# A change to a kernel

A Trainium2 kernel in raw Bass. Each change is traced through the code before it is run; then its result is given, and at the end why.

## The inputs

From the reference program:

~~~python
kernel_name = 'mk_xattn_ffn_d1_seqx_r4_2b2fab'
~~~

The reference program's inputs, by name, type and shape:

~~~text
x: float32 [16, 128, 256]
ctx_1024: float32 [16, 128, 256]
mask_Bx1x1xS2_ik0: int32 [16, 1, 1, 128]
mask_1x1xSxS2_ik0: int32 [1, 1, 128, 128]
L0_xattn_Wq: float32 [256, 256]
L0_xattn_bq: float32 [256]
L0_xattn_Wk: float32 [256, 256]
L0_xattn_bk: float32 [256]
L0_xattn_Wv: float32 [256, 256]
L0_xattn_bv: float32 [256]
L0_ffn_Ws1: float32 [256, 1024]
L0_ffn_bs1: float32 [1024]
L0_ffn_Ws2: float32 [512, 256]
L0_ffn_bs2: float32 [256]
L0_ffn_We1: float32 [12, 256, 1536]
L0_ffn_be1: float32 [12, 1536]
L0_ffn_We2: float32 [12, 768, 256]
L0_ffn_be2: float32 [12, 256]
L0_ffn_Wr: float32 [256, 12]
L0_ffn_br: float32 [12]
~~~

## The kernel

This version passes the check below. Parts that the changes do not touch are left out, as marked.

~~~python
import concourse.bass as bass
from concourse import mybir
P = 128
B, S, D = 16, 128, 256
H, HD = 16, 16
N = B * S
PAIRS = B // 2
E = 12
HR, HS = 3 * D, 2 * D
KC = D // P
TAU = 1.5
EPS = 1e-5
FILL = -1e30
TILES = N // P
SLOTS = (2 * N + (P - 1) * E + (E - 2)) // P
RING = 3
# ... lines 17 to 19 left out
VW = 2 * HD
ROWS = E + 2
BW = 2 * HR + D
SHARED_ROW, V_ROW = E, E + 1
C_ID, C_UP = 0, P
# ... lines 25 to 31 left out
def build(nc, x_d, ctx_d, pad_d, sub_d, wq_d, wk_d, wv_d, bq_d, bk_d, bias_d, ws1_d, ws2_d, w1_d,
# ... lines 33 to 36 left out
    vec, act, pool, pe_ = nc.vector, nc.scalar, nc.gpsimd, nc.tensor
    xn2_dram = nc.dram_tensor("xn2_dram", (N, D), f32, kind="Internal").ap()
    rows_in = nc.dram_tensor("rows_in", (SLOTS * P, D), f32, kind="Internal").ap()
# ... lines 40 to 47 left out
    def put(name, shape, dt, where=at):
        t = nc.alloc_sbuf_tensor_at(name, shape, dt, offset=where[0])
        offset_of[name] = where[0]
        where[0] += (size(shape, dt) + 31) // 32 * 32
        return t
# ... lines 53 to 55 left out
    bias_tab = put("bias_tab", [2 * ROWS, BW], f32r)
# ... lines 57 to 59 left out
    sel_v = put("sel_v", [2 * ROWS, P], f32r)
# ... lines 61 to 63 left out
    wr = put("wr", [P, KC, E], f32)
    br = put("br", [P, E], f32)
    logits = put("logits", [P, TILES, E], f32)
    xrow = put("xrow", [P, D], f32)
# ... lines 68 to 81 left out
    tab_ring = put("tab_ring", [P, SLOTS], i32)
# ... lines 83 to 100 left out
    xn2p = put("xn2p", [P, 2, D], f32, own)
    cbuf = put("cbuf", [P, 2, D], f32, own)
# ... lines 103 to 110 left out
    aTh = [put(f"aTh{i}", [P, KC, 256], f32r, low) for i in range(2)]
    aTl = [put(f"aTl{i}", [P, KC, 256], f32r, low) for i in range(2)]
# ... lines 113 to 115 left out
    v_sb = [put(f"v_sb{i}", [P, 2, H, VW], f32, low) for i in range(2)]
    prob = [put(f"prob{i}", [P, 2, 4, P], f32, low) for i in range(2)]
    probT = put("probT", [P, 2, 4, P], f32, low)
    assert low[0] <= ring_at + 2 * SLOT_W * 4, low[0] - ring_at - 2 * SLOT_W * 4
    wk1 = [work_at[0]]
    xn1 = put("xn1", [P, 2, D], f32, wk1)
    att = put("att", [P, D], f32, wk1)
    rden = put("rden", [P, H], f32, wk1)
    nmax = put("nmax", [P, 2, 4], f32, wk1)
    bqs = put("bqs", [P, 4], f32, wk1)
    bqc = put("bqc", [P, 4], f32, wk1)
# ... lines 127 to 133 stand in the diff
    pro = [offset_of["stage1"]]
    wq_raw = put("wq_raw", [P, KC, 512], f32, pro)
    wk_raw = put("wk_raw", [P, KC, 512], f32, pro)
    wv_raw = put("wv_raw", [P, KC, D], f32, pro)
# ... lines 138 to 161 left out
    slot_r = put("slot_r", [P, SLOTS], f32, rt)
    assert rt[0] <= nc.sbuf_top
    ga = [ring_at]
    gath = put("gath", [P, TILES, 2, D], f32, ga)
    ident = const[:, C_ID:C_ID + P]
    ps_s = nc.alloc_psum_tensor("ps_s", [P, 4, 512], f32)
# ... lines 168 to 173 stand in the diff
        "const_in", "x_in", "x_rest_in", "ctx_in", "wq_in", "wk_in", "wv_in"))
    bias_in, mask_in, misc_in, zero_out, shared_in = map(sem, (
# ... lines 176 to 178 left out
    scores_ready, shifted, maxed, exp_done, pt_ready, pt_copied, pv_done, normed = map(sem, (
        "scores_ready", "shifted", "maxed", "exp_done", "pt_ready", "pt_copied", "pv_done", "normed"))
    ot_copied, ot_ready = sem("ot_copied"), sem("ot_ready")
    xb_ready, xb_hi, xb_free, ln1_var, ln1_rs, ln2_var, ln2_rs, xn1_ready, xn2_ready, xn2_saved = map(sem, (
# ... lines 183 to 189 left out
    xrow_in, xt_ready, xt_hi, xt_lo = map(sem, ("xrow_in", "xt_ready", "xt_hi", "xt_lo"))
# ... lines 191 to 196 left out
    y_ready, y_done, y_out, sel_up_ready, sel_down_ready = map(sem, (
        "y_ready", "y_done", "y_out", "sel_up_ready", "sel_down_ready"))
    raw1_in, raw2_in, conv_hi, converted = map(sem, ("raw1_in", "raw2_in", "conv_hi", "converted"))
    gathered = [sem(f"gathered{t}") for t in range(TILES)]
    combined, stored = sem("combined"), sem("stored")
    PLAN = [["cT", "v"], ["xT", "k0"], ["r", "k1", "q0"], ["l", "q1"]]
    PROJ = [s for unit in PLAN for s in unit if s not in "rl"]
    HI = [s for s in PROJ if s != "v"]
    def steps(n, first, last):
        return [s for s in PLAN[n] if (s not in "rl" or not first) and (s in "rl" or not last)]
    def before(p, n, k, first, last):
        base = len(PROJ) if first else 9 * p + 5
        return base + sum(len(steps(m, first, last)) for m in range(n)) + k
    def index_of(s, p, first, last):
        n = [s in unit for unit in PLAN].index(True)
# ... lines 212 to 220 left out
    UNITS = 4 * PAIRS
    PAIR_STEPS_END = 9 * (PAIRS - 1) + 5 + 2
    block = nc.Block()
    with block:
        @block.sync
        def _(sp):
            sp.dma_start(const[:, :], const_d).then_inc(const_in, 16)
            sp.dma_start(x_all[:, 0:4 * D].rearrange("p (t d) -> p t d", d=D),
                         x_d[0:4 * P, :].rearrange("(t p) d -> p t d", p=P)).then_inc(x_in, 16)
            sp.dma_start(cbuf[:, :, :], ctx_d[0:2 * P, :].rearrange("(t p) d -> p t d", p=P)).then_inc(ctx_in, 16)
# ... lines 231 to 243 left out
            sp.wait_ge(xb_ready, PROJ.index("cT") + 1)
            load_ctx(1)
            def save_xn2(q):
                sp.wait_ge(xn2_ready, q + 1)
                sp.dma_start(xn2_all[:, bass.ds(q * 2 * D, 2 * D)], xn2p[:, :, :].rearrange("p t d -> p (t d)")).then_inc(xn2_saved, 16)
                sp.dma_start(xn2_dram[bass.ds(q * 2 * P, 2 * P), :].rearrange("(t p) d -> p t d", p=P),
                             xn2p[:, :, :]).then_inc(xn2_saved, 16)
            def pair(p, par, first, last):
                if not last:
                    sp.wait_ge(xb_ready, index_of("cT", p, first, last) + 1)
# ... lines 254 to 257 left out
            with sp.Fori(0, (PAIRS - 4) // 2) as i:
                pair(i * 2 + 1, 1, False, False)
                pair(i * 2 + 2, 0, False, False)
            pair(PAIRS - 3, 1, False, False)
# ... lines 262 to 287 stand in the diff
            sp.wait_ge(stored, 16 * TILES)
        @block.tensor
        def _(pe):
            def transposes(dst, src, n):
                for c in range(KC):
                    for b in range(n):
# ... lines 294 to 307 stand in the diff
                        cols = slice((2 * int(s[1]) + gg) * P, (2 * int(s[1]) + gg + 1) * P)
# ... lines 309 to 315 stand in the diff
                    for b in range(2):
# ... lines 317 to 337 stand in the diff
                b, u = n // 2, n % 2
                U = p * 4 + n
                if not (isinstance(p, int) and p == 0 and n < 2):
                    pe.wait_ge(shifted, U - 1)
                for jj in range(2):
                    j = 2 * u + jj
                    pe_.matmul(ps_s[:, j, :].rearrange("p (g t) -> p g t", g=4), ident_b[:, :],
                               mask_b[:, bass.ds(p * 2 + b, 1), :].broadcast_to([P, 4, P]), start=True, stop=False)
                for jj in range(2):
                    j = 2 * u + jj
                    for g in range(4):
                        for k in (k_hi, k_lo):
                            last = pe_.matmul(ps_s[:, j, g * P:(g + 1) * P],
                                              q_st[par][32 * j:32 * j + 32, g, b * P:(b + 1) * P],
# ... lines 352 to 376 stand in the diff
                for g in range(4):
                    last = pe_.transpose(ps_o[:, g * P:(g + 1) * P], outT[:, g * P:(g + 1) * P], ident)
                last.then_inc(ot_ready, 1)
            pe.wait_ge(consts_ready, 1)
# ... lines 381 to 387 stand in the diff
                for n in range(4):
# ... lines 389 to 412 stand in the diff
                full = 2 * (HR if routed else HS)
                if u == 0:
# ... lines 415 to 417 left out
                if not (isinstance(t, int) and t == 0):
# ... lines 419 to 433 left out
            def hid_transposes(t, u, routed):
                nch = (HR if routed else HS) // 2 // P
                pe.wait_ge(hid_done[u], t + 1)
                if not (isinstance(t, int) and t == 0):
                    pe.wait_ge(ht_lo[u], t)
                for c in range(nch):
                    last = pe_.transpose(ps_t[:, u, c * P:(c + 1) * P], hid[u][:, c * P:(c + 1) * P], ident)
                last.then_inc(ht_ready[u], 1)
            def x_transposes(t):
                pe.wait_ge(xrow_in, (t + 1) * 16)
                if not (isinstance(t, int) and t == 0):
                    pe.wait_ge(xt_lo, t)
                for c in range(KC):
                    last = pe_.transpose(ps_x[:, c * P:(c + 1) * P], xrow[:, c * P:(c + 1) * P], ident)
                last.then_inc(xt_ready, 1)
            def down(t, s, routed, place):
                nch = (HR if routed else HS) // 2 // P
                w1 = W1R if routed else W1S
                w2 = W2R if routed else W2S
                pe.wait_ge(ht_lo[0], t + 1)
                pe.wait_ge(ht_lo[1], t + 1)
                if routed:
                    pe.wait_ge(sel_down_ready, s + 1)
                if not (isinstance(t, int) and t == 0):
                    pe.wait_ge(y_done, t)
                n = 0
                for u in range(2):
                    for c in range(nch):
                        for h, off in ((hTh, 2 * w1), (hTh, 2 * w1 + w2), (hTl, 2 * w1)):
                            a = off + (u * nch + c) * D
                            pe_.matmul(ps_o[:, 0:D], h[u][:, c, :], weights(place, a, D), start=n == 0, stop=False)
                            n += 1
                sel = sel_down if routed else sel_s
                lo_col = 2 * HR if routed else 2 * HS
                pe_.matmul(ps_o[:, 0:D], sel[:, :], bias_tab[:, lo_col:lo_col + D], start=False, stop=True)\
                    .then_inc(y_ready, 1)
# ... lines 470 to 476 left out
            for j in range(TILES):
                last = pe_.matmul(ps_o[:, TILES * E:(TILES + 1) * E], ones_b[:, :], chosen[:, j, :],
                                  start=j == 0, stop=j == TILES - 1)
            last.then_inc(ranks_ready, 1)
            pe.wait_ge(rows_ready, 1)
            pe.wait_ge(xb_free, PAIR_STEPS_END + 2)
# ... lines 483 to 521 stand in the diff
        def _(sc):
            sc.dma_start(bias_raw[:, :], bias_d).then_inc(bias_in, 16)
            sc.dma_start(pad_b[:, :], pad_d.partition_broadcast(P)).then_inc(mask_in, 16)
            sc.dma_start(sub_b[:, :], sub_d).then_inc(mask_in, 16)
            sc.dma_start(bqs[:, :], bq_d).then_inc(misc_in, 16)
            sc.dma_start(bks[:, :], bk_d).then_inc(misc_in, 16)
            sc.dma_start(wr[:, :, :], wr_d.rearrange("(c p) n -> p c n", p=P)).then_inc(misc_in, 16)
            sc.dma_start(br[:, :], br_d.partition_broadcast(P)).then_inc(misc_in, 16)
            sc.wait_ge(zero_ready, 1)
            sc.dma_start(rows_in.rearrange("(s p) d -> p s d", p=P),
                         y_row[:, :].rearrange("p (o d) -> p o d", o=1).broadcast_to([P, SLOTS, D])).then_inc(zero_out, 16)
            sc.wait_ge(wq_in, 16)
            act.activation(wqh[:, :, :], wq_raw[:, :, :], ACT.Identity).then_inc(w_hi, 1)
            sc.wait_ge(wk_in, 16)
            act.activation(wkh[:, :, :], wk_raw[:, :, :], ACT.Identity).then_inc(w_hi, 1)
            sc.wait_ge(wv_in, 16)
# ... lines 538 to 601 stand in the diff
                half_w = (HR if routed else HS) // 2
                sc.wait_ge(up_ready[u], t + 1)
                if not (isinstance(t, int) and t == 0):
                    sc.wait_ge(hid_done[u], t)
                act.activation(gel[u][:, 0:half_w], ps_s[:, 2 * u + 1, 0:half_w], ACT.Gelu)\
                    .then_inc(gelu_done[u], 1)
            def hid_hi(t, u, routed):
                nch = (HR if routed else HS) // 2 // P
                sc.wait_ge(ht_ready[u], t + 1)
                if not (isinstance(t, int) and t == 0):
                    sc.wait_ge(y_ready, t)
                act.activation(hTh[u][:, 0:nch, :], ps_t[:, u, 0:nch * P].rearrange("p (c n) -> p c n", c=nch),
                               ACT.Identity).then_inc(ht_hi[u], 1)
            def x_hi(t):
                sc.wait_ge(xt_ready, t + 1)
                if not (isinstance(t, int) and t == 0):
                    sc.wait_ge(up_ready[1], t)
                act.activation(xTh[:, :, :], ps_x[:, 0:D].rearrange("p (c n) -> p c n", c=KC), ACT.Identity)\
                    .then_inc(xt_hi, 1)
            def pick_up(s):
                if not (isinstance(s, int) and s == 0):
                    sc.wait_ge(up_ready[1], s + TILES)
                act.activation(sel_up[:, :], sel_ind[:, bass.ds(s, 1)].broadcast_to([2 * ROWS, P]), ACT.Identity)\
                    .then_inc(sel_up_ready, 1)
            def pick_down(s):
                if not (isinstance(s, int) and s == 0):
# ... lines 628 to 659 stand in the diff
            def chain(ins):
                own_steps[0] += 1
# ... lines 662 to 667 left out
            for par in range(2):
                vec.memset(v_sb[par][:, :, :, HD:VW], 0.0).then_inc(mstep, 1)
# ... lines 670 to 687 left out
            def ln1_stats(pp):
                for b in range(2):
                    vec.bn_stats(bn1[:, b, :], x_all[:, bass.ds((pp * 2 + b) * D, D)]).then_inc(ln1_bn, 1)
                ve.wait_ge(ln1_bn, pp * 2 + 2)
# ... lines 692 to 695 left out
            def ln1_apply(pp):
                ve.wait_ge(ln1_rs, pp + 1)
                for b in range(2):
                    last = vec.tensor_scalar(xn1[:, b, :], x_all[:, bass.ds((pp * 2 + b) * D, D)], mv1[:, b, 0:1],
                                             rs1[:, b:b + 1], ALU.subtract, ALU.mult)
# ... lines 701 to 703 left out
            for n, (lo, raw, hi) in enumerate(((wql, wq_raw, wqh), (wkl, wk_raw, wkh), (wvl, wv_raw, wvh))):
                ve.wait_ge(w_hi, n + 1)
# ... lines 706 to 737 stand in the diff
                    ln1_apply(1)
            ve.wait_ge(mask_in, 32)
# ... lines 740 to 748 left out
            vec.tensor_scalar(mask_b[:, :, :], keep[:, :, :], -FILL, FILL, ALU.mult, ALU.add).then_inc(masks_ready, 1)
            ve.wait_ge(x_rest_in, 16)
            def softmax_shift(U, n):
                u = n % 2
                ve.wait_ge(scores_ready, U + 1)
                src = ps_s[:, 2 * u:2 * u + 2, :].rearrange("p j (g t) -> p j g t", g=4)
                if not (isinstance(U, int) and U == 0):
                    ve.wait_ge(shifted, U)
# ... lines 757 to 763 stand in the diff
            def norm(p, b):
                ve.wait_ge(ot_ready, p * 2 + b + 1)
                o = ps_o[:, :].rearrange("p (h d) -> p h d", d=VW)
# ... lines 767 to 773 left out
                vec.tensor_tensor(xs, xs, att[:, :], ALU.add).then_inc(normed, 1)
# ... lines 775 to 783 left out
            def ln2_apply(q):
# ... lines 785 to 787 left out
                for b in range(2):
                    last = vec.tensor_scalar(xn2p[:, b, :], x_all[:, bass.ds((q * 2 + b) * D, D)], mv2[:, b, 0:1],
                                             rs2[:, b:b + 1], ALU.subtract, ALU.mult)
                last.then_inc(xn2_ready, 1)
            def pair(p, par, first, last):
                for n in range(4):
# ... lines 794 to 803 stand in the diff
                        ln2_apply(p - 1)
                    if n == 1 and not last and not (isinstance(p, int) and p + 2 >= PAIRS):
# ... lines 806 to 808 left out
                    if n == 3 and not last and not (isinstance(p, int) and p + 2 >= PAIRS):
                        ve.wait_ge(xb_ready, index_of("xT", p, first, last) + 1)
                        ln1_apply(p + 2)
# ... lines 812 to 818 stand in the diff
                return a.rearrange("p (t o) -> p t o", o=1).broadcast_to(three)
            rank = const[:, C_RANK:C_RANK + E].rearrange("p (o e) -> p o e", o=1).broadcast_to(three)
            ve.wait_ge(xb_free, PAIR_STEPS_END + 2)
            chain(vec.tensor_scalar(lg[:, :, :], logits[:, :, :], 1.0 / TAU, None, ALU.mult))
# ... lines 823 to 830 left out
            vec.tensor_tensor(ex[:, :], top[:, 1, :], top[:, 0, :], ALU.subtract).then_inc(gap_ready, 1)
            vec.tensor_tensor(chosen[:, :, :], pick1[:, :, :], pick2[:, :, :], ALU.add).then_inc(chosen_ready, 1)
# ... lines 833 to 875 left out
            def hid_lo(t, u, routed):
                nch = (HR if routed else HS) // 2 // P
                ve.wait_ge(ht_hi[u], t + 1)
                vec.tensor_tensor(hTl[u][:, 0:nch, :], ps_t[:, u, 0:nch * P].rearrange("p (c n) -> p c n", c=nch),
                                  hTh[u][:, 0:nch, :].bitcast(f32), ALU.subtract).then_inc(ht_lo[u], 1)
            def x_lo(t):
                ve.wait_ge(xt_hi, t + 1)
                vec.tensor_tensor(xTl[:, :, :], ps_x[:, 0:D].rearrange("p (c n) -> p c n", c=KC),
                                  xTh[:, :, :].bitcast(f32), ALU.subtract).then_inc(xt_lo, 1)
            def y_copy(t, s, routed):
                ve.wait_ge(y_ready, t + 1)
                if routed:
                    if not (isinstance(s, int) and s == 0):
                        ve.wait_ge(y_out, 16 * s)
                    vec.tensor_copy(y_row[:, :], ps_o[:, 0:D]).then_inc(y_done, 1)
# ... lines 891 to 918 stand in the diff
                ve.wait_ge(gathered[t], 32)
                a = x_all[:, t * D:(t + 1) * D]
                for k in range(2):
                    vec.scalar_tensor_tensor(a, gath[:, t, k, :], w_top[:, k, t:t + 1], a, ALU.mult, ALU.add)\
# ... lines 923 to 925 left out
        def _(gp):
            def rstd(var_sem, out_sem, mv, ve_t, rs_t, q, step_sem):
                gp.wait_ge(var_sem, q + 1)
                pool.tensor_tensor(ve_t[:, :], mv[:, :, 1], eps[:, :], ALU.add).then_inc(step_sem, 1)
                gp.wait_ge(step_sem, q + 1)
                pool.tensor_tensor(rs_t[:, :], ve_t[:, :], half[:, :], ALU.pow).then_inc(out_sem, 1)
            def convert(src, hi_ap, lo_ap, count):
                pool.tensor_scalar(hi_ap, src, 1.0, 0.0, ALU.mult, ALU.add).then_inc(conv_hi, 1)
                gp.wait_ge(conv_hi, count)
                return pool.tensor_tensor(lo_ap, src, hi_ap.bitcast(f32), ALU.subtract)
            gp.wait_ge(consts_ready, 1)
            rstd(ln1_var, ln1_rs, mv1, ve1, rs1, 0, pstep)
            rstd(ln1_var, ln1_rs, mv1, ve1, rs1, 1, pstep)
            gp.wait_ge(shared_in, 32)
            SH = RING - 1
# ... lines 941 to 949 left out
            gp.wait_ge(converted, 1)
# ... lines 951 to 959 left out
            def expert(e):
                r = e % RING
                gp.wait_ge(raw1_in, 16 * (e + 1))
                convert(stage1[:, :], ring[:, r, 0:W1R], ring[:, r, W1R:2 * W1R], 2 * e + 3).then_inc(pconv, 1)
                gp.wait_ge(pconv, e + 1)
                if e + 1 < E:
                    load_raw1(e + 1)
                gp.wait_ge(raw2_in, 16 * (e + 1))
                convert(stage2[:, :], ring[:, r, 2 * W1R:2 * W1R + W2R], ring[:, r, 2 * W1R + W2R:], 2 * e + 4)\
                    .then_inc(converted, 1)
# ... lines 970 to 976 stand in the diff
            gp.wait_ge(rows_ready, 1)
            gp.wait_ge(zero_out, 16)
            gp.wait_ge(xn2_saved, 32 * PAIRS)
# ... lines 980 to 985 left out
            gp.wait_ge(tables_ready, 1)
            for e in range(2, E):
                if e == 2:
                    gp.wait_ge(y_done, TILES)
                else:
                    done = gp.value_load(tab_cum[0:1, e - RING:e - RING + 1], min_val=1, max_val=SLOTS + TILES)
                    gp.wait_ge(y_done, done)
                    pool.tensor_tensor(ptick[:, :], half[:, 0:1], half[:, 0:1], ALU.add)
                expert(e)
            gp.wait_ge(y_done, TILES + SLOTS)
            gp.wait_ge(y_out, 16 * SLOTS)
# ... lines 997 to 1002 left out
def kernel(**inputs):
# ... lines 1004 to 1017 left out
    bias = np.zeros((2, ROWS, BW), np.float32)
# ... lines 1019 to 1047 left out
~~~

## The check

Each version is built for the chip and then run in the instruction-level simulator with its race detector on. The run must end, and the outputs must be finite and agree with the reference within bounds. A version can fail by a data race, a semaphore race, a deadlock, NaN or inf, wrong values, a read of memory that it has not written, or a refusal by the build. The simulator fills memory that was never written with NaN and refuses most reads of bytes that still belong to an earlier tile.

## Change 1, to the kernel above

~~~diff
--- before.py
+++ after.py
@@ -127,7 +127,7 @@
     bks = put("bks", [P, 4], f32, wk1)
     xn2T = put("xn2T", [P, KC, 256], f32, wk1)
     outT = put("outT", [P, 4 * P], f32, wk1)
-    q_cut = put("q_cut", [P, 2, 256], f32r, wk1)
+    q_cut = put("q_cut", [P, 4, 256], f32r, wk1)
     sub_b = put("sub_b", [P, S], i32, wk1)
     keep_s = put("keep_s", [P, S], f32, wk1)
     assert wk1[0] <= at[0]
@@ -168,6 +168,8 @@
     ps_t = nc.alloc_psum_tensor("ps_t", [P, 2, 512], f32)
     ps_o = nc.alloc_psum_tensor("ps_o", [P, 512], f32)
     ps_x = nc.alloc_psum_tensor("ps_x", [P, 512], f32)
+    step_bank = [ps_x[:, :], ps_t[:, 1, :]]
+    assert len(step_bank) == 2
     def sem(name):
         return nc.alloc_semaphore(name)
     const_in, x_in, x_rest_in, ctx_in, wq_in, wk_in, wv_in = map(sem, (
@@ -262,26 +264,25 @@
             save_xn2(PAIRS - 3)
             save_xn2(PAIRS - 2)
             save_xn2(PAIRS - 1)
-            def load_row(src, t, s, n):
+            def load_row(src, t, s):
                 if not (isinstance(t, int) and t == 0):
                     sp.wait_ge(xt_ready, t)
                 sp.dma_start(xrow[:, :], src[bass.ds(s * P, P), :]).then_inc(xrow_in, 16)
             sp.wait_ge(xn2_saved, 32 * PAIRS)
-            load_row(xn2_dram, 0, 0, 0)
+            load_row(xn2_dram, 0, 0)
             with sp.Fori(1, TILES) as s:
-                load_row(xn2_dram, s, s, 0)
+                load_row(xn2_dram, s, s)
             sp.wait_ge(scattered, 16 * 2 * TILES)
-            load_row(rows_in, TILES, 0, 0)
-            sp.wait_ge(xt_ready, TILES + 1)
-            sp.dma_start(xrow[:, :], rows_in[P:2 * P, :]).then_inc(xrow_in, 16)
             def store_y(s):
                 sp.wait_ge(y_done, TILES + s + 1)
                 sp.dma_start(rows_out[bass.ds(s * P, P), :], y_row[:, :]).then_inc(y_out, 16)
-            with sp.Fori(2, SLOTS) as s:
-                load_row(rows_in, s + TILES, s, 0)
-                store_y(s - 2)
-            store_y(SLOTS - 2)
-            store_y(SLOTS - 1)
+            for s in range(3):
+                load_row(rows_in, s + TILES, s)
+            with sp.Fori(3, SLOTS) as s:
+                store_y(s - 3)
+                load_row(rows_in, s + TILES, s)
+            for s in range(SLOTS - 3, SLOTS):
+                store_y(s)
             for t in range(TILES):
                 sp.wait_ge(combined, 2 * (t + 1))
                 sp.dma_start(out_d[t * P:(t + 1) * P, :], x_all[:, t * D:(t + 1) * D]).then_inc(stored, 16)
@@ -294,14 +295,17 @@
                         last = pe_.transpose(dst[:, (c * n + b) * P:(c * n + b + 1) * P],
                                              src[:, b, c * P:(c + 1) * P], ident)
                 return last
-            def step(s, pp, par, idx):
-                pe.wait_ge(xb_free, idx)
+            def step(s, pp, par, idx, bank):
+                before_it = idx - (0 if s == "v" else 1)
+                if not (isinstance(before_it, int) and before_it <= 0):
+                    pe.wait_ge(xb_free, before_it)
+                ps = step_bank[bank]
                 if s == "xT":
                     pe.wait_ge(xn1_ready, pp + 1)
-                    last = transposes(ps_x, xn1, 2)
+                    last = transposes(ps, xn1, 2)
                 elif s == "cT":
                     pe.wait_ge(ctx_in, 16 * (pp + 1))
-                    last = transposes(ps_x, cbuf, 2)
+                    last = transposes(ps, cbuf, 2)
                 elif s[0] in "qk":
                     wh, wl, a = (wqh, wql, 0) if s[0] == "q" else (wkh, wkl, 1)
                     for gg in range(2):
@@ -309,7 +313,7 @@
                         n = 0
                         for w, t in ((wh, aTh), (wh, aTl), (wl, aTh)):
                             for c in range(KC):
-                                last = pe_.matmul(ps_x[:, gg * 256:(gg + 1) * 256], w[:, c, cols], t[a][:, c, :],
+                                last = pe_.matmul(ps[:, gg * 256:(gg + 1) * 256], w[:, c, cols], t[a][:, c, :],
                                                   start=n == 0, stop=n == 5)
                                 n += 1
                 else:
@@ -317,21 +321,22 @@
                         n = 0
                         for t, w in ((aTh, wvh), (aTh, wvl), (aTl, wvh)):
                             for c in range(KC):
-                                pe_.matmul(ps_x[:, b * D:(b + 1) * D], t[1][:, c, b * P:(b + 1) * P], w[:, c, :],
+                                pe_.matmul(ps[:, b * D:(b + 1) * D], t[1][:, c, b * P:(b + 1) * P], w[:, c, :],
                                            start=n == 0, stop=False)
                                 n += 1
-                        last = pe_.matmul(ps_x[:, b * D:(b + 1) * D], sel_v[:, :], bias_tab[:, 0:D],
+                        last = pe_.matmul(ps[:, b * D:(b + 1) * D], sel_v[:, :], bias_tab[:, 0:D],
                                           start=False, stop=True)
                 last.then_inc(xb_ready, 1)
-            def router(s, q, idx):
-                pe.wait_ge(xb_free, idx)
+            def router(s, q, idx, bank):
+                pe.wait_ge(xb_free, idx - (1 if s == "r" else 0))
+                ps = step_bank[bank]
                 if s == "r":
                     pe.wait_ge(xn2_ready, q + 1)
-                    last = transposes(ps_x, xn2p, 2)
+                    last = transposes(ps, xn2p, 2)
                 else:
                     for b in range(2):
                         for c in range(KC):
-                            last = pe_.matmul(ps_x[:, b * E:(b + 1) * E], xn2T[:, c, b * P:(b + 1) * P], wr[:, c, :],
+                            last = pe_.matmul(ps[:, b * E:(b + 1) * E], xn2T[:, c, b * P:(b + 1) * P], wr[:, c, :],
                                               start=c == 0, stop=c == KC - 1)
                 last.then_inc(xb_ready, 1)
             def scores(p, par, n):
@@ -352,25 +357,23 @@
                                               k[par][32 * j:32 * j + 32, g, b * P:(b + 1) * P],
                                               start=False, stop=g == 3 and k is k_lo)
                 last.then_inc(scores_ready, 1)
-            def prob_transposes(U, n):
+            def prob_transposes(U, n, jj):
                 pe.wait_ge(exp_done, U + 1)
-                if not (isinstance(U, int) and U == 0):
-                    pe.wait_ge(pt_copied, U)
-                for jj in range(2):
-                    for g in range(4):
-                        last = pe_.transpose(ps_t[:, jj, g * P:(g + 1) * P], prob[n % 2][:, jj, g, :], ident)
+                if not (isinstance(U, int) and U == 0 and jj == 0):
+                    pe.wait_ge(pt_copied, 2 * U + jj)
+                for g in range(4):
+                    last = pe_.transpose(ps_t[:, 0, g * P:(g + 1) * P], prob[n % 2][:, jj, g, :], ident)
                 last.then_inc(pt_ready, 1)
-            def values(U, n, par, batch):
+            def values(U, n, par, batch, jj):
                 b, u = n // 2, n % 2
-                pe.wait_ge(pt_copied, U + 1)
-                if u == 0 and not (isinstance(batch, int) and batch == 0):
+                pe.wait_ge(pt_copied, 2 * U + jj + 1)
+                if u == 0 and jj == 0 and not (isinstance(batch, int) and batch == 0):
                     pe.wait_ge(normed, batch)
-                for jj in range(2):
-                    for g in range(4):
-                        h = 4 * g + 2 * u + jj
-                        j = 2 * u + jj
-                        last = pe_.matmul(ps_o[32 * j:32 * j + VW, g * P:(g + 1) * P], v_sb[par][:, b, h, :],
-                                          probT[:, jj, g, :], start=True, stop=True)
+                for g in range(4):
+                    h = 4 * g + 2 * u + jj
+                    j = 2 * u + jj
+                    last = pe_.matmul(ps_o[32 * j:32 * j + VW, g * P:(g + 1) * P], v_sb[par][:, b, h, :],
+                                      probT[:, jj, g, :], start=True, stop=True)
                 last.then_inc(pv_done, 1)
             def out_transposes(batch):
                 pe.wait_ge(ot_copied, batch + 1)
@@ -381,7 +384,7 @@
             pe.wait_ge(w_ready, 3)
             pe.wait_ge(bias_ready, 1)
             for k, s in enumerate(PROJ):
-                step(s, 0, 0, k)
+                step(s, 0, 0, k, k % 2)
             pe.wait_ge(masks_ready, 1)
             pe.wait_ge(misc_in, 16 * 4)
             def pair(p, par, first, last):
@@ -389,24 +392,36 @@
                     if n == 0:
                         pe.wait_ge(xb_free, before(p, 0, 0, first, last))
                     scores(p, par, n)
-                    if not (first and n == 0):
-                        prob_transposes(p * 4 + n - 1, (n - 1) % 4)
-                    for k, st in enumerate(steps(n, first, last) or [None]):
-                        idx = before(p, n, k, first, last)
-                        if st in ("r", "l"):
-                            router(st, p - 1, idx)
-                        elif st:
-                            step(st, p + 1, 1 - par, idx)
-                        if k == 0 and not (first and n == 0):
-                            values(p * 4 + n - 1, (n - 1) % 4, par if n else 1 - par, p * 2 + n // 2)
-                    if n % 2 == 0 and not (first and n == 0):
-                        out_transposes(p * 2 + n // 2 - 1)
+                    rest = list(enumerate(steps(n, first, last)))
+                    prev = not (first and n == 0)
+                    pn, ppar, pbatch = (n - 1) % 4, par if n else 1 - par, p * 2 + (n - 1) // 2
+                    def next_step():
+                        if rest:
+                            k, st = rest.pop(0)
+                            idx, bank = before(p, n, k, first, last), before(par, n, k, first, last) % 2
+                            if st in ("r", "l"):
+                                router(st, p - 1, idx, bank)
+                            else:
+                                step(st, p + 1, 1 - par, idx, bank)
+                    if prev:
+                        prob_transposes(p * 4 + n - 1, pn, 0)
+                    next_step()
+                    if prev:
+                        prob_transposes(p * 4 + n - 1, pn, 1)
+                        values(p * 4 + n - 1, pn, ppar, pbatch, 0)
+                    next_step()
+                    if prev:
+                        values(p * 4 + n - 1, pn, ppar, pbatch, 1)
+                    next_step()
+                    if n % 2 == 0 and prev:
+                        out_transposes(pbatch)
             each_pair(pe, pair)
-            prob_transposes(UNITS - 1, 3)
-            values(UNITS - 1, 3, 1, B - 1)
+            for jj in range(2):
+                prob_transposes(UNITS - 1, 3, jj)
+                values(UNITS - 1, 3, 1, B - 1, jj)
             out_transposes(B - 1)
-            router("r", PAIRS - 1, PAIR_STEPS_END)
-            router("l", PAIRS - 1, PAIR_STEPS_END + 1)
+            router("r", PAIRS - 1, PAIR_STEPS_END, PAIR_STEPS_END % 2)
+            router("l", PAIRS - 1, PAIR_STEPS_END + 1, (PAIR_STEPS_END + 1) % 2)
             def up(t, s, u, routed, place):
                 half_w = (HR if routed else HS) // 2
                 w1 = W1R if routed else W1S
@@ -483,39 +498,38 @@
             pe.wait_ge(conv_hi, 1)
             pe.wait_ge(converted, 1)
             x_transposes(0)
-            def tile(t, s, routed, first, place, prev, last):
+            def tile(t, s, routed, place, prev, prev_routed=None, last=False):
+                if prev is not None:
+                    hid_transposes(t - 1, 0, prev_routed)
                 up(t, s, 0, routed, place)
-                if not first:
-                    hid_transposes(t - 1, 1, routed)
+                if prev is not None:
+                    hid_transposes(t - 1, 1, prev_routed)
                 up(t, s, 1, routed, place)
                 if not last:
                     x_transposes(t + 1)
-                if not first:
-                    down(t - 1, s - 1, routed, prev)
-                hid_transposes(t, 0, routed)
-            SH = RING - 1
-            tile(0, 0, False, True, SH, SH, False)
-            with pe.Fori(1, TILES - 1) as s:
-                tile(s, s, False, False, SH, SH, False)
-            tile(TILES - 1, TILES - 1, False, False, SH, SH, True)
-            hid_transposes(TILES - 1, 1, False)
-            down(TILES - 1, TILES - 1, False, SH)
-            def look(s):
-                place = pe.value_load(tab_ring[0:1, bass.ds(s, 1)], min_val=0, max_val=RING - 1)
+                if prev is not None:
+                    down(t - 1, s - 1, prev_routed, prev)
+            def ring_place(s):
+                return pe.value_load(tab_ring[0:1, bass.ds(s, 1)], min_val=0, max_val=RING - 1)
+            def expert_ready(s):
                 need = pe.value_load(tab_need[0:1, bass.ds(s, 1)], min_val=2, max_val=E + 1)
                 pe.wait_ge(converted, need)
-                return place
-            x_transposes(TILES)
+            SH = RING - 1
+            tile(0, 0, False, SH, None)
+            with pe.Fori(1, TILES) as s:
+                tile(s, s, False, SH, SH, False)
             pe.wait_ge(tables_ready, 1)
-            place = look(0)
-            tile(TILES, 0, True, True, place, place, False)
+            place = ring_place(0)
+            expert_ready(0)
+            tile(TILES, 0, True, place, SH, False)
             with pe.Fori(1, SLOTS - 1) as s:
-                prev = pe.value_load(tab_ring[0:1, bass.ds(s - 1, 1)], min_val=0, max_val=RING - 1)
-                place = look(s)
-                tile(s + TILES, s, True, False, place, prev, False)
-            prev = pe.value_load(tab_ring[0:1, SLOTS - 2:SLOTS - 1], min_val=0, max_val=RING - 1)
-            place = look(SLOTS - 1)
-            tile(TILES + SLOTS - 1, SLOTS - 1, True, False, place, prev, True)
+                prev, place = ring_place(s - 1), ring_place(s)
+                expert_ready(s)
+                tile(s + TILES, s, True, place, prev, True)
+            prev, place = ring_place(SLOTS - 2), ring_place(SLOTS - 1)
+            expert_ready(SLOTS - 1)
+            tile(TILES + SLOTS - 1, SLOTS - 1, True, place, prev, True, True)
+            hid_transposes(TILES + SLOTS - 1, 0, True)
             hid_transposes(TILES + SLOTS - 1, 1, True)
             down(TILES + SLOTS - 1, SLOTS - 1, True, place)
         @block.scalar
@@ -538,64 +552,79 @@
             act.activation(wvh[:, :, :], wv_raw[:, :, :], ACT.Identity).then_inc(w_hi, 1)
             sc.wait_ge(consts_ready, 1)
             sc.wait_ge(misc_in, 64)
-            def step(s, pp, par, idx):
+            def step(s, pp, par, idx, bank):
+                ps = step_bank[bank]
                 sc.wait_ge(xb_ready, idx + 1)
                 if s in ("xT", "cT"):
-                    act.activation(aTh[s == "cT"][:, :, :], ps_x[:, :].rearrange("p (c n) -> p c n", c=KC),
+                    act.activation(aTh[s == "cT"][:, :, :], ps[:, :].rearrange("p (c n) -> p c n", c=KC),
                                    ACT.Identity).then_inc(xb_hi, 1)
                 elif s[0] in "qk":
                     for gg in range(2):
                         g = 2 * int(s[1]) + gg
-                        src = ps_x[:, gg * 256:(gg + 1) * 256]
+                        src = ps[:, gg * 256:(gg + 1) * 256]
                         if s[0] == "q":
-                            last = act.activation(q_cut[:, gg, :], src, ACT.Identity, bias=bqc[:, g:g + 1],
+                            last = act.activation(q_cut[:, g, :], src, ACT.Identity, bias=bqc[:, g:g + 1],
                                                   scale=const[:, C_LOQ:C_LOQ + 1])
                         else:
                             last = act.activation(k_hi[par][:, g, :], src, ACT.Identity, bias=bks[:, g:g + 1])
                     last.then_inc(xb_hi, 1)
                 else:
                     act.activation(v_sb[par][:, :, :, 0:HD],
-                                   ps_x[:, :].rearrange("p (b h d) -> p b h d", b=2, h=H), ACT.Identity)\
+                                   ps[:, :].rearrange("p (b h d) -> p b h d", b=2, h=H), ACT.Identity)\
                         .then_inc(xb_free, 1)
-            def prob_copy(U):
-                sc.wait_ge(pt_ready, U + 1)
+            EXP_AT = 1
+            def prob_copy(U, jj):
+                sc.wait_ge(pt_ready, 2 * U + jj + 1)
                 if not (isinstance(U, int) and U == 0):
-                    sc.wait_ge(pv_done, U)
-                act.activation(probT[:, :, :, :], ps_t[:, :, :].rearrange("p j (g t) -> p j g t", g=4),
+                    sc.wait_ge(pv_done, 2 * U + jj - 1)
+                act.activation(probT[:, jj, :, :], ps_t[:, 0, :].rearrange("p (g t) -> p g t", g=4),
                                ACT.Identity).then_inc(pt_copied, 1)
             def out_copy(batch):
-                sc.wait_ge(pv_done, batch * 2 + 2)
+                sc.wait_ge(pv_done, batch * 4 + 4)
                 act.activation(outT[:, :], ps_o[:, :], ACT.Identity).then_inc(ot_copied, 1)
             def exp(U, n):
                 sc.wait_ge(shifted, U + 1)
                 act.activation(prob[n % 2][:, :, :, :], prob[n % 2][:, :, :, :], ACT.Exp, scale=1.0 / HD ** 0.5)\
                     .then_inc(exp_done, 1)
-            def router(s, idx):
+            def router(s, idx, bank):
                 if s == "r":
+                    ps = step_bank[bank]
                     sc.wait_ge(xb_ready, idx + 1)
-                    act.activation(xn2T[:, :, :], ps_x[:, :].rearrange("p (c n) -> p c n", c=KC), ACT.Identity)\
+                    act.activation(xn2T[:, :, :], ps[:, :].rearrange("p (c n) -> p c n", c=KC), ACT.Identity)\
                         .then_inc(xb_free, 1)
             for k, s in enumerate(PROJ):
-                step(s, 0, 0, k)
+                step(s, 0, 0, k, k % 2)
             def pair(p, par, first, last):
                 for n in range(4):
-                    if not (first and n == 0):
-                        prob_copy(p * 4 + n - 1)
-                    for k, s in enumerate(steps(n, first, last)):
-                        idx = before(p, n, k, first, last)
-                        if s in "rl":
-                            router(s, idx)
-                        else:
-                            step(s, p + 1, 1 - par, idx)
-                        if k == 0 and n % 2 == 0 and not (first and n == 0):
-                            out_copy(p * 2 + n // 2 - 1)
-                    if n % 2 == 0 and not steps(n, first, last):
-                        out_copy(p * 2 + n // 2 - 1)
-                    exp(p * 4 + n, n)
+                    U = p * 4 + n - 1
+                    rest = list(enumerate(steps(n, first, last)))
+                    prev = not (first and n == 0)
+                    def next_step():
+                        if rest:
+                            k, st = rest.pop(0)
+                            idx, bank = before(p, n, k, first, last), before(par, n, k, first, last) % 2
+                            if st in "rl":
+                                router(st, idx, bank)
+                            else:
+                                step(st, p + 1, 1 - par, idx, bank)
+                    if prev:
+                        prob_copy(U, 0)
+                    next_step()
+                    if prev:
+                        prob_copy(U, 1)
+                    if EXP_AT == 1:
+                        exp(p * 4 + n, n)
+                    next_step()
+                    if EXP_AT == 2:
+                        exp(p * 4 + n, n)
+                    if n % 2 == 0 and prev:
+                        out_copy(p * 2 + (n - 1) // 2)
+                    next_step()
             each_pair(sc, pair)
-            prob_copy(UNITS - 1)
+            for jj in range(2):
+                prob_copy(UNITS - 1, jj)
             out_copy(B - 1)
-            router("r", PAIR_STEPS_END)
+            router("r", PAIR_STEPS_END, PAIR_STEPS_END % 2)
             sc.wait_ge(gap_ready, 1)
             act.activation(ex[:, :], ex[:, :], ACT.Exp).then_inc(ex_ready, 1)
             def gelu(t, u, routed):
@@ -628,32 +657,32 @@
                     sc.wait_ge(y_ready, s + TILES)
                 act.activation(sel_down[:, :], sel_ind[:, bass.ds(s, 1)].broadcast_to([2 * ROWS, P]), ACT.Identity)\
                     .then_inc(sel_down_ready, 1)
-            def tile(t, s, routed, first, last):
+            def tile(t, s, routed, prev_routed=None, last=False):
+                if prev_routed is not None:
+                    hid_hi(t - 1, 0, prev_routed)
                 gelu(t, 0, routed)
-                if not first:
-                    hid_hi(t - 1, 1, routed)
+                if prev_routed is not None:
+                    hid_hi(t - 1, 1, prev_routed)
+                    if prev_routed:
+                        pick_down(s - 1)
                 gelu(t, 1, routed)
                 if not last:
+                    x_hi(t + 1)
                     if routed:
                         pick_up(s + 1)
-                    x_hi(t + 1)
-                if routed:
-                    pick_down(s)
-                hid_hi(t, 0, routed)
             x_hi(0)
-            tile(0, 0, False, True, False)
-            with sc.Fori(1, TILES - 1) as s:
-                tile(s, s, False, False, False)
-            tile(TILES - 1, TILES - 1, False, False, True)
-            hid_hi(TILES - 1, 1, False)
+            tile(0, 0, False)
+            with sc.Fori(1, TILES) as s:
+                tile(s, s, False, False)
             sc.wait_ge(tables_ready, 1)
             pick_up(0)
-            x_hi(TILES)
-            tile(TILES, 0, True, True, False)
+            tile(TILES, 0, True, False)
             with sc.Fori(1, SLOTS - 1) as s:
-                tile(s + TILES, s, True, False, False)
-            tile(TILES + SLOTS - 1, SLOTS - 1, True, False, True)
+                tile(s + TILES, s, True, True)
+            tile(TILES + SLOTS - 1, SLOTS - 1, True, True, True)
+            hid_hi(TILES + SLOTS - 1, 0, True)
             hid_hi(TILES + SLOTS - 1, 1, True)
+            pick_down(SLOTS - 1)
         @block.vector
         def _(ve):
             own_steps = [0]
@@ -706,32 +735,34 @@
                 vec.tensor_tensor(lo[:, :, :], raw[:, :, :], hi[:, :, :].bitcast(f32), ALU.subtract).then_inc(w_ready, 1)
                 if n == 0:
                     ln1_apply(0)
-            def step(s, pp, par, idx, hi_idx):
+            def step(s, pp, par, idx, hi_idx, bank):
+                ps = step_bank[bank]
                 if s in HI:
                     ve.wait_ge(xb_hi, hi_idx + 1)
                 if s in ("xT", "cT"):
                     a = int(s == "cT")
-                    vec.tensor_tensor(aTl[a][:, :, :], ps_x[:, :].rearrange("p (c n) -> p c n", c=KC),
+                    vec.tensor_tensor(aTl[a][:, :, :], ps[:, :].rearrange("p (c n) -> p c n", c=KC),
                                       aTh[a][:, :, :].bitcast(f32), ALU.subtract).then_inc(xb_free, 1)
                 elif s[0] in "qk":
                     for gg in range(2):
                         g = 2 * int(s[1]) + gg
-                        src = ps_x[:, gg * 256:(gg + 1) * 256]
+                        src = ps[:, gg * 256:(gg + 1) * 256]
                         if s[0] == "q":
                             last = vec.scalar_tensor_tensor(q_st[par][:, g, :], src, bqs[:, g:g + 1],
-                                                            q_cut[:, gg, :].bitcast(f32), ALU.add, ALU.subtract)
+                                                            q_cut[:, g, :].bitcast(f32), ALU.add, ALU.subtract)
                         else:
                             last = vec.scalar_tensor_tensor(k_lo[par][:, g, :], src, bks[:, g:g + 1],
                                                             k_hi[par][:, g, :].bitcast(f32), ALU.add, ALU.subtract)
                     last.then_inc(xb_free, 1)
-            def router(s, q, idx):
+            def router(s, q, idx, bank):
+                ps = step_bank[bank]
                 if s == "l":
                     ve.wait_ge(xb_ready, idx + 1)
-                    vec.tensor_tensor(logits[:, bass.ds(q * 2, 2), :], ps_x[:, 0:2 * E].rearrange("p (t e) -> p t e", e=E),
+                    vec.tensor_tensor(logits[:, bass.ds(q * 2, 2), :], ps[:, 0:2 * E].rearrange("p (t e) -> p t e", e=E),
                                       br[:, :].rearrange("p (o e) -> p o e", o=1).broadcast_to([P, 2, E]), ALU.add)\
                         .then_inc(xb_free, 1)
             for k, s in enumerate(PROJ):
-                step(s, 0, 0, k, HI.index(s) if s in HI else 0)
+                step(s, 0, 0, k, HI.index(s) if s in HI else 0, k % 2)
                 if s == "xT":
                     ln1_stats(1)
                     ve.wait_ge(xb_ready, k + 1)
@@ -757,7 +788,7 @@
                 vec.tensor_reduce(nmax[:, :, :], src, AX.X, ALU.max, negate=True).then_inc(maxed, 1)
                 ve.wait_ge(maxed, U + 1)
                 if not (isinstance(U, int) and U < 2):
-                    ve.wait_ge(pt_ready, U - 1)
+                    ve.wait_ge(pt_ready, 2 * (U - 1))
                 vec.tensor_tensor(prob[n % 2][:, :, :, :], src,
                                   nmax[:, :, :].rearrange("p j (g o) -> p j g o", o=1).broadcast_to([P, 2, 4, P]), ALU.add)\
                     .then_inc(shifted, 1)
@@ -794,10 +825,11 @@
                     softmax_shift(p * 4 + n, n)
                     for k, st in enumerate(steps(n, first, last) or [None]):
                         idx = before(p, n, k, first, last)
+                        bank = before(par, n, k, first, last) % 2
                         if st in ("r", "l"):
-                            router(st, p - 1, idx)
+                            router(st, p - 1, idx, bank)
                         elif st:
-                            step(st, p + 1, 1 - par, idx, (p + 1) * len(HI) + (HI.index(st) if st in HI else 0))
+                            step(st, p + 1, 1 - par, idx, (p + 1) * len(HI) + (HI.index(st) if st in HI else 0), bank)
                     if n == 0 and not first:
                         norm(p - 1, 1)
                     if n == 1 and not first:
@@ -812,7 +844,7 @@
             each_pair(ve, pair)
             norm(PAIRS - 1, 1)
             ln2_apply(PAIRS - 1)
-            router("l", PAIRS - 1, PAIR_STEPS_END + 1)
+            router("l", PAIRS - 1, PAIR_STEPS_END + 1, (PAIR_STEPS_END + 1) % 2)
             base_steps = own_steps[0]
             three = [P, TILES, E]
             def over_experts(a):
@@ -891,28 +923,26 @@
                 else:
                     a = x_all[:, bass.ds(s * D, D)]
                     vec.tensor_tensor(a, ps_o[:, 0:D], a, ALU.add).then_inc(y_done, 1)
-            def tile(t, s, routed, first, last):
+            def tile(t, s, routed, prev_routed=None, last=False):
+                if prev_routed is not None:
+                    hid_lo(t - 1, 0, prev_routed)
                 gate(t, 0, routed)
-                if not first:
-                    hid_lo(t - 1, 1, routed)
+                if prev_routed is not None:
+                    hid_lo(t - 1, 1, prev_routed)
                 gate(t, 1, routed)
                 if not last:
                     x_lo(t + 1)
-                if not first:
-                    y_copy(t - 1, s - 1, routed)
-                hid_lo(t, 0, routed)
+                if prev_routed is not None:
+                    y_copy(t - 1, s - 1 if routed == prev_routed else TILES - 1, prev_routed)
             x_lo(0)
-            tile(0, 0, False, True, False)
-            with ve.Fori(1, TILES - 1) as s:
-                tile(s, s, False, False, False)
-            tile(TILES - 1, TILES - 1, False, False, True)
-            hid_lo(TILES - 1, 1, False)
-            y_copy(TILES - 1, TILES - 1, False)
-            x_lo(TILES)
-            tile(TILES, 0, True, True, False)
+            tile(0, 0, False)
+            with ve.Fori(1, TILES) as s:
+                tile(s, s, False, False)
+            tile(TILES, 0, True, False)
             with ve.Fori(1, SLOTS - 1) as s:
-                tile(s + TILES, s, True, False, False)
-            tile(TILES + SLOTS - 1, SLOTS - 1, True, False, True)
+                tile(s + TILES, s, True, True)
+            tile(TILES + SLOTS - 1, SLOTS - 1, True, True, True)
+            hid_lo(TILES + SLOTS - 1, 0, True)
             hid_lo(TILES + SLOTS - 1, 1, True)
             y_copy(TILES + SLOTS - 1, SLOTS - 1, True)
             for t in range(TILES):
@@ -970,7 +1000,7 @@
                 gp.wait_ge(converted, e + 2)
                 if e + 1 < E:
                     load_raw2(e + 1)
-            gp.wait_ge(pv_done, UNITS)
+            gp.wait_ge(pv_done, 2 * UNITS)
             gp.wait_ge(normed, B)
             gp.wait_ge(xb_free, PAIR_STEPS_END + 2)
             expert(0)
~~~

### Trace

1. The diff in order.
 - `q_cut` grows from [P,2,256] to [P,4,256].
 - `step_bank = [ps_x[:, :], ps_t[:, 1, :]]`: projection steps now alternate between two PSUM banks.
 - Sync: `load_row` loses an argument. Loads run up to three slots ahead of `store_y`.
 - PE `step`/`router`: the `xb_free` wait drops by one, except for "v" and "l".
 - PE `prob_transposes`/`values`: split by `jj`. Both halves use bank `ps_t[:, 0]`, and `pt_ready`, `pt_copied` and `pv_done` count twice per unit.
 - PE `pair`: new interleave of steps and halves.
 - PE, ACT and DVE `tile`: hidden transposes move into the next tile, and the shared and routed phases join.
 - ACT: `prob_copy` by halves, `EXP_AT = 1`, `out_copy` at `batch * 4 + 4`.
 - DVE: bank argument, and `pt_ready` at `2 * (U - 1)`.
 - GpSimd: `pv_done` at `2 * UNITS`.

2. `q_cut` grows by 2 * 256 * 4 = 2048 bytes per partition, under `assert wk1[0] <= at[0]`. The sizes that set `work_at` and the rest of `at` are left out, so this total cannot be formed.

3. Is the bank parity the same on all three engines? `before(par, ...)` has base 9*par+5, and the index has base 9p+5. With par = p mod 2 these agree mod 2. The first pair has base 7 in both, and the prologue uses `k % 2`. At the end, r is 70 and l is 71, passed as `PAIR_STEPS_END % 2` and the next. The banks agree. Prob transposes use `ps_t[:, 0]`, a different 2 KiB bank from `ps_t[:, 1]`.

4. Can the looser `xb_free` count be met by the wrong step? ACT frees v and r; DVE frees the others.
 - k0 follows xT, which follows v. DVE's free of xT needs `xb_hi`, which ACT raises after its v copy. The Trainium skill's queue description has ScalarE as strict FIFO, so v is counted first.
 - k1 at index j waits for j-1 and reuses k0's bank. Could r's free by ACT stand in for k0's? PE's r waits `xn2_ready`, raised by `ln2_apply(p - 1)`. DVE issues that at n == 1 after its k0 subtraction, in the same FIFO. So k0's free comes first.
 - q0 at index j reuses r's bank, and k1's free needs an `xb_hi` that ACT raises after r's copy.
 - l waits for all earlier steps. q1 follows l and q0, both freed by DVE in order.
 These counts hold.

5. Do the operands of each step exist? v reads `aTh[1]`/`aTl[1]` and waits for the full `idx`, which includes cT. k0 waits for j-1, which includes cT. q0's wait covers xT. In the prologue v waits 1, xT waits 1, k0 waits 2 and q0 waits 4, so these reads are covered.

6. The halves of a unit: PE's `prob_transposes(U, n, 1)` waits `pt_copied` 2U+1, raised by ACT's `prob_copy(U, 0)`, which is ahead of the first step on ACT. `prob_copy(U, 1)` waits `pv_done` 2U, i.e. both halves of unit U-1, so `probT[:, 1]` is free. `prob_copy(U, 0)` waits 2U-1, which covers `values(U-1, ..., 0)`. `out_copy` for batch 0 runs with U = 1 and waits 4 = 2 units * 2. No cycle shows here.

7. Where do the steps now fall among the halves? At n = 0, `steps` gives ["cT", "v"]. PE runs `prob_transposes(.., 0)`, cT, `prob_transposes(.., 1)`, `values(.., 0)`, then v, then `values(.., 1)`. The old code issued `values` at `k == 0`, after cT and before v. So v has moved ahead of the second half of `values`.
 Which buffer does each use? Take pair p = 1, par = 1. The v step is `step("v", 2, 0, ...)`, and ACT writes `v_sb[0][:, :, :, 0:HD]`. The values call is `values(3, 3, 0, 1, 1)`, because `ppar` is `par if n else 1 - par` = 0. It reads `v_sb[par][:, b, h, :]` = `v_sb[0][:, 1, h, :]` with h = 4g + 3. Same tensor, same bytes in columns 0:16.

8. Does anything hold ACT's write back until that read is done? The v copy on ACT has one wait, `sc.wait_ge(xb_ready, idx + 1)`, met by v's last matmul, which PE issues before `values(3, 3, 0, 1, 1)`. ACT work ahead of it:
 - `prob_copy(3, 0)`, waiting `pv_done` 5;
 - cT;
 - `prob_copy(3, 1)`, waiting `pv_done` 6;
 - `exp(4, 0)`, waiting `shifted` 5.
 The second half of unit 3 raises `pv_done` to 8. `out_copy(1)` waits for 8, but it stands after the second `next_step()` on ACT, hence after the v copy.
 Does `shifted` 5 imply it? DVE's `softmax_shift(4, 0)` needs scores of unit 4 and `pt_ready` 2 * 3 = 6. The scores precede these values on PE. `norm(p - 1, 1)` would need the values, but it follows the shift on DVE. So no chain reaches `values(.., 1)`.

9. Could PE order save it? PE does start the four value matmuls right after v's matmuls, but a semaphore raised by v's last matmul lets ACT start at the same moment. Program order on PE says nothing about ACT; the Trainium skill's architecture overview has engines running in parallel, ordered only by semaphores. The write to `v_sb[0]` by ACT and the read by PE are unordered. The same pattern repeats at n = 0 for every pair from 1 to 6, with alternating buffers. The last pair has no v step. If the write wins, pair p-1's last heads use pair p+1's V.

10. Remaining places. The joined phases:
 - `load_row` of slot s needs `xt_ready` s+TILES, raised in tile s-2; `store_y(s - 3)` needs `down` of slot s-3, also in tile s-2. No cycle appears.
 - `hid_hi(t - 1, 0)` waits `y_ready` t-1, i.e. `down(t - 2)`, issued in the tile before.
 - `pick_down(s - 1)` waits for the earlier `y_ready`.
 - `y_copy` at the transition is called with `TILES - 1` and False, so it updates the right `x_all` tile.
 GpSimd waits `2 * UNITS` = 64, matching 32 units * 2.

11. Weighing: the wait counts and bank alternation hold on the printed lines, and the space assert cannot be settled. The fault that stands on every schedule as an unordered pair is ACT's v copy into `v_sb[1 - par]` against PE's second half of `values`, first met in pair 1 at n = 0. The forecast is that the race detector reports a data race there.

Verdict before the run: it fails with a data race (chance of passing: 5 in 100).

### Result

The version failed with a data race.

~~~text
RaceCondition: Single-core race (core 0)
WRITE(v_sb0_116) without proper synchronization with prior op READ(v_sb0_116) which is PE instruction #313, but this WRITE is only synchronized with PE instructions through #312.
Prior Instruction I-769 :  PE Matmult wait:S[pt_copied]>=R[PE_tmp_766] out=[dt.float32@ps_o_set+49152:[[512, 32], [1, 128]]] in=[dt.float32@probT_120_set+512:[[1024, 128], [1, 128]], dt.float32@v_sb0_116_set+608:[[1024, 128], [1, 32]]] start_tensor_calc=True stop_tensor_calc=True tile_size=(128, 32) tile_position=(0, 96) 
Current Instruction I-3232 : ACT Activation wait:S[xb_ready]>=R[Activation_tmp_3229] out=[dt.float32@v_sb0_116_set:[[1024, 128], [32, 32], [1, 16]]] in=[dt.float32@ps_t_set+512:[[1024, 128], [1, 512]], 0, 1, 0] func=ActivationFunctionType.Identity  update:S[xb_free]++1
~~~

## Trying a fix

Steps 7 to 9 found it: I-3232 is ACT's v copy into `v_sb0`, waiting only `xb_ready`; I-769, PE instruction #313, is the unfinished `values(.., 1)` read. Pair p's copy must wait `pv_done` 8p, all of pair p-1's halves; that keeps PE's new interleave.

~~~diff
--- before.py
+++ after.py
@@ -570,4 +570,6 @@
                     last.then_inc(xb_hi, 1)
                 else:
+                    if not (isinstance(pp, int) and pp < 2):
+                        sc.wait_ge(pv_done, 8 * (pp - 1))
                     act.activation(v_sb[par][:, :, :, 0:HD],
                                    ps[:, :].rearrange("p (b h d) -> p b h d", b=2, h=H), ACT.Identity)\
~~~

With `pp` = p+1 the wait is 8p, reached only when unit 4p-1 has finished both halves. The last of these needs `pt_copied` 8p, raised by `prob_copy(U, 1)`, which ACT issues before the v copy, so no cycle arises. The next `pv_done` increment needs a later ACT copy, so the count is safe. A hidden fault in the joined expert phases remains the main risk. Chance of passing: 83 in 100.

The patched version passed the check.

The run confirms that the wait for `pv_done` 8p ends the race and closes no cycle; the patched version was not run on a chip. The patch cures the fault: the count is that of the last read of the buffer. It gives up the overlap of ACT's v copy with `values(.., 1)`. Another place is PE's `pair`, issuing `values(.., 1)` before the second `next_step()`, which gives up part of the new interleave.

## Why change 1 failed

Engines run in parallel, ordered only by semaphores, as the Trainium skill's architecture overview has it and as the message shows: a semaphore raised by v's last matmul covers the PE work issued up to it, not the reads issued after. The kernel before the change was safe because it issued `values` at `k == 0`, before v on PE, so `xb_ready` covered both halves. On ACT, `out_copy` with its wait for `pv_done` also stood ahead of the v copy; the change moved it behind. A chip could therefore mix in the wrong V; not run.

The trace in hindsight. The forecast was right. Step 7 decided it by placing v ahead of `values(.., 1)`, and step 8 showed that no ACT wait ahead of the copy reaches `pv_done` 8. Step 2 rested on left-out sizes; since the simulator ran, the build's space assert held. The waits of step 8 recount correctly: 5, 6, 8. Step 10's view of the joined phases was not settled by the first stop, but the patched version, which keeps those lines, ran to the end and agrees with it in the simulator.

To carry over. When work on one engine is split and another step is slipped between the halves, check that the consumer's write is still ordered after every read of the bytes it overwrites, either by the slipped step's semaphore or by another wait.
